# A change to a kernel

A Trainium2 kernel in Tile for eight cores. Each change is traced through the code before it is run; then its result is given, and at the end why.

## The inputs

From the reference program:

~~~python
kernel_name = 'mk_macaron_d1_jaxref_r4_8f3172'
~~~

The reference program's inputs, by name, type and shape, before any split over the cores:

~~~text
L0_attn_x: bfloat16 [2, 1024, 512]
L0_attn_w_qkv: bfloat16 [1536, 512]
L0_attn_w_out: bfloat16 [512, 512]
L0_attn_b_out: bfloat16 [512]
L0_ffn_gate_up_proj: bfloat16 [8, 704, 512]
L0_ffn_down_proj: bfloat16 [8, 512, 352]
L0_ffn_router_w: bfloat16 [8, 512]
~~~

## The kernel

This version passes the check below.

~~~python
from concourse import mybir, bass
from concourse.masks import make_identity, make_upper_triangular
from concourse.libnrt import PhysicalAddress, get_dma_mask_from_physical, logical_to_physical_core_id
from concourse.kernels.custom_comms.operand import DstId, remote_transfer
G8 = [list(range(8))]
BF = mybir.dt.bfloat16
F32 = mybir.dt.float32
I32 = mybir.dt.int32
ACT = mybir.ActivationFunctionType
ALU = mybir.AluOpType
AX = mybir.AxisListType
E, H, D = 8, 352, 512
W = 118
HS = (0, 118, 234)
C = 128
LIMIT = C
SCALE = float(32 ** -0.5)
SAFE = 40.0
UNSAFE_ABOVE = (SAFE / SCALE) ** 2
SHARD = ("core_a", "core_b", "hbm")
def input_shard_spec():
    return {
        "L0_attn_x": ("core_a", ("core_b", "hbm"), None),
        "L0_ffn_gate_up_proj": (SHARD, None, None),
        "L0_ffn_down_proj": (SHARD, None, None),
    }
def engine_split(arm, ranks, per):
    odd = arm.node_id_4 & 1
    base = arm.logical - arm.logical % 8
    ps = logical_to_physical_core_id(arm.logical, odd, trn_type="TRN2")
    taken, res = 0, []
    for r in ranks:
        pd = logical_to_physical_core_id(base + r, odd, trn_type="TRN2")
        free = get_dma_mask_from_physical(ps, pd) & ~taken
        mine = [e for e in range(16) if free >> e & 1][:per]
        assert len(mine) == per, (ps, pd, len(mine))
        m = sum(1 << e for e in mine)
        taken |= m
        res.append((r, PhysicalAddress.from_phys(pd), m))
    return res
def group4_send(tc, cc, sem, src_of, dst_of):
    for arm in tc.SwitchCoreId([mybir.EngineType.Pool]):
        me = arm.logical % 8
        grp = [me // 4 * 4 + i for i in range(4)]
        cc.remote_dma_fused([
            remote_transfer(
                dst_ids=[DstId(rid=pa.rid, pnc=pa.pnc)], dma_engine_mask=m,
                remote_sem=sem.sem, src=src_of(r % 4), dst=dst_of(me % 4))
            for r, pa, m in engine_split(arm, grp, 4)])
def kernel(tc, ins, outs):
    nc = tc.nc
    x_in = ins["L0_attn_x"]
    wqkv, wout, bout = ins["L0_attn_w_qkv"], ins["L0_attn_w_out"], ins["L0_attn_b_out"]
    gup, dpj, rw = ins["L0_ffn_gate_up_proj"], ins["L0_ffn_down_proj"], ins["L0_ffn_router_w"]
    out = outs[0]
    pid = nc.sync.partition_id()
    hg = pid % 4
    with tc.sbuf_pool(name="const", bufs=1) as cp, tc.sbuf_pool(name="work", bufs=2) as wp:
        guT = [cp.tile([128, 8, 4 * 2 * W], BF, name=f"guT{p}") for p in range(3)]
        dpT = [cp.tile([128, 8, 3 * 256], BF, name=f"dpT{i}") for i in range(2)]
        hA = [cp.tile([128, 4, 4, 128], BF, name=f"hA{t}") for t in range(2)]
        oA = [cp.tile([128, 4, 128], BF, name=f"oA{t}") for t in range(2)]
        gath = [cp.tile([128, 8, 512], BF, name=f"gath{i}") for i in range(2)]
        shared = [t[:] for t in guT + dpT + hA + oA + gath]
        coll_cm = tc.collective(replica_groups=G8, shared_outs=shared, sems=12)
        cc = coll_cm.__enter__()
        S_W, S_H, S_O, S_F, S_P = cc.sems[0:5], cc.sems[5:7], cc.sems[7:9], cc.sems[9:11], cc.sems[11]
        ld_cm = tc.sbuf_pool(name="ld", bufs=1)
        ld = ld_cm.__enter__()
        x0 = cp.tile([128, 2, 512], BF, name="x0")
        gp = [ld.tile([W, 2, 512], BF, name=f"gp{p}") for p in range(3)]
        dp0 = ld.tile([128, 4, 352], BF, name="dp0")
        rw0 = cp.tile([8, 512], BF, name="rw0")
        wq0 = ld.tile([128, 3, 512], BF, name="wq0")
        wo0 = ld.tile([128, 4, 512], BF, name="wo0")
        bo0 = cp.tile([1, 512], BF, name="bo0")
        xv = x_in[0].rearrange("(t p) d -> p t d", p=128)
        gv = gup[0].rearrange("(s h) d -> h s d", s=2)
        nc.sync.dma_start(out=x0[:, 0, :], in_=xv[:, 0, :])
        nc.scalar.dma_start(out=x0[:, 1, :], in_=xv[:, 1, :])
        nc.sync.dma_start(out=gp[0][:], in_=gv[HS[0]:HS[0] + W])
        nc.scalar.dma_start(out=rw0[:], in_=rw[:, :])
        for p in (1, 2):
            nc.sync.dma_start(out=gp[p][:], in_=gv[HS[p]:HS[p] + W])
        nc.sync.dma_start(out=dp0[:], in_=dpj[0].rearrange("(c p) h -> p c h", p=128))
        def late_loads():
            nc.gpsimd.tensor_copy(wq0[0:1, 0, 0:1], gu_mine[1][0:1, 0, 0, 0:1])
            nc.gpsimd.tensor_copy(wo0[0:1, 0, 0:1], gu_mine[1][0:1, 0, 0, 0:1])
            wq_v = wqkv[:, :].rearrange("(s r) d -> r s d", s=3)
            nc.sync.dma_start(out=wq0[:], in_=wq_v[bass.ds(hg * 128, 128)])
            nc.sync.dma_start(out=wo0[:], in_=wout[:, :].rearrange("(c p) d -> p c d", p=128))
            nc.sync.dma_start(out=bo0[:], in_=bout[:].rearrange("(a d) -> a d", a=1))
        ident = cp.tile([128, 128], BF, name="ident")
        make_identity(nc, ident[:])
        triu = cp.tile([128, 128], BF, name="triu")
        make_upper_triangular(nc, triu[:], val=1.0, diag=True)
        iota = cp.tile([128, C], BF, name="iota")
        nc.gpsimd.iota(iota[:], pattern=[[1, C]], base=1, channel_multiplier=0, allow_small_or_imprecise_dtypes=True)
        ones_row = cp.tile([1, 128], BF, name="ones_row")
        nc.vector.memset(ones_row[:], 1.0)
        ones_sq = cp.tile([128, 128], BF, name="ones_sq")
        nc.vector.memset(ones_sq[:], 1.0)
        mhalf = cp.tile([128, 1], F32, name="mhalf")
        nc.vector.memset(mhalf[:], -0.5)
        heads = cp.tile([128, 4], BF, name="heads")
        nc.vector.memset(heads[:], 0.0)
        for h in range(4):
            nc.vector.memset(heads[h * 32:(h + 1) * 32, h:h + 1], 1.0)
        gu_mine = [ld.tile([128, 4, 2, W], BF, name=f"gu_mine{p}") for p in range(3)]
        dp_mine = [ld.tile([128, 3, 256], BF, name=f"dp_mine{i}") for i in range(2)]
        for i in range(2):
            nc.vector.memset(dp_mine[i][:], 0.0)
        wqT = cp.tile([128, 4, 384], BF, name="wqT")
        woT = cp.tile([128, 4, 512], BF, name="woT")
        rwT = cp.tile([128, 4, 8], BF, name="rwT")
        res = [cp.tile([128, 512], F32, name=f"res{t}") for t in range(2)]
        acc = [cp.tile([128, 512], F32, name=f"acc{t}") for t in range(2)]
        fin = [cp.tile([128, 2, 256], BF, name=f"fin{i}") for i in range(2)]
        hT = cp.tile([128, 4, 256], BF, name="hT")
        hs = [cp.tile([128, 512], BF, name=f"h{t}") for t in range(2)]
        cw = [cp.tile([128, 8], F32, name=f"cw{t}") for t in range(2)]
        sel = [cp.tile([128, 8], BF, name=f"sel{t}") for t in range(2)]
        oh = [cp.tile([128, 8, C], BF, name=f"oh{t}") for t in range(2)]
        wo = [cp.tile([128, 8, C], BF, name=f"wo{t}") for t in range(2)]
        ohT = [cp.tile([128, 8, 128], BF, name=f"ohT{t}") for t in range(2)]
        keep = cp.tile([128, 1], F32, name="keep")
        def norm(src, h):
            st = wp.tile([128, 6], F32, name="bnst")
            nc.vector.bn_stats(out=st[:], in_=src)
            mv = wp.tile([128, 2], F32, name="mv")
            nc.vector.bn_aggr(out=mv[:], in_=st[:])
            ve = wp.tile([128, 1], F32, name="ve")
            nc.vector.tensor_scalar(ve[:], mv[:, 1:2], 1e-5, None, ALU.add)
            rs = wp.tile([128, 1], F32, name="rs")
            nc.gpsimd.tensor_tensor(rs[:], ve[:], mhalf[:], ALU.pow)
            nc.vector.tensor_scalar(h, src, mv[:, 0:1], rs[:], ALU.subtract, ALU.mult)
        def transpose4(dst, h, ps, tag):
            tp = ps.tile([128, 4, 128], BF, tag=tag, name="tph")
            for c in range(4):
                nc.tensor.transpose(tp[:, c, :], h[:, c * 128:(c + 1) * 128], ident[:])
            nc.vector.tensor_copy(dst, tp[:])
        def route(t, src, ps, tag, pertile):
            norm(src, hs[t][:])
            transpose4(hT[:, :, t * 128:(t + 1) * 128], hs[t], ps, tag)
            lp = ps.tile([128, 8], F32, tag=tag, name="lp")
            for c in range(4):
                nc.tensor.matmul(lp[:], hT[:, c, t * 128:(t + 1) * 128], rwT[:, c, :], start=c == 0, stop=c == 3)
            m8 = wp.tile([128, 8], F32, name="m8")
            nc.vector.max(m8[:], lp[:])
            nm = wp.tile([128, 1], F32, name="nm")
            nc.gpsimd.tensor_scalar(nm[:], m8[:, 0:1], -1.0, None, ALU.mult)
            mr = wp.tile([128, 8], F32, name="mr")
            nc.gpsimd.memset(mr[:], 3.0e38)
            nc.vector.tensor_copy(mr[:, 0:2], m8[:, 0:2])
            rp = wp.tile([128, 8], F32, name="rp")
            nc.vector.match_replace(rp[:], mr[:], lp[:], -3.0e38)
            nc.vector.tensor_tensor(sel[t][:], rp[:], lp[:], ALU.not_equal)
            ex = wp.tile([128, 8], F32, name="ex")
            nc.scalar.activation(ex[:], lp[:], ACT.Exp, bias=nm[:])
            sp = ps.tile([128, 8], F32, tag=tag, name="sp")
            before = 0 if pertile else t
            for u in range(before):
                nc.tensor.matmul(sp[:], ones_sq[:], sel[u][:], start=u == 0, stop=False)
            nc.tensor.matmul(sp[:], triu[:], sel[t][:], start=before == 0, stop=True)
            n = C // 2 if pertile else C
            ohv, wov = (a[t][:].rearrange("p a b -> p (a b)")[:, :8 * n].rearrange("p (a b) -> p a b", a=8) for a in (oh, wo))
            sl = wp.tile([128, 8], BF, name="sl")
            nc.vector.tensor_tensor(sl[:], sp[:], sel[t][:], ALU.mult)
            nc.vector.tensor_tensor(ohv, iota[:, :n].unsqueeze(1).to_broadcast([128, 8, n]), sl[:].unsqueeze(2).to_broadcast([128, 8, n]), ALU.is_equal)
            sm = wp.tile([128, 1], F32, name="sm")
            nc.vector.scalar_tensor_tensor(ex[:], ex[:], 1.0, sel[t][:], ALU.mult, ALU.mult, accum_out=sm[:])
            rc = wp.tile([128, 1], F32, name="rc")
            nc.vector.reciprocal(rc[:], sm[:])
            nc.vector.tensor_scalar(cw[t][:], ex[:], rc[:], 0.25, ALU.mult, ALU.mult)
            cwb = wp.tile([128, 8], BF, name="cwb")
            nc.vector.tensor_copy(cwb[:], cw[t][:])
            nc.gpsimd.tensor_tensor(wov, ohv, cwb[:].unsqueeze(2).to_broadcast([128, 8, n]), ALU.mult)
        def experts(psf, wf, wfb, base, pertile, on_sum):
            limit = C // 2 if pertile else LIMIT
            if pertile:
                hgt = [wfb.tile([128, 2, 8, C // 2], BF, name=f"hgt{c}") for c in range(4)]
            else:
                hg_ = [wfb.tile([128, 4, 4, C], BF, name=f"hg{i}") for i in range(2)]
            def picked(e, c):
                return hgt[c][:, :, e, :] if pertile else hg_[e // 4][:, c, e % 4, :]
            aT = [wfb.tile([128, 3, 2, C], BF, name=f"aT{i}") for i in range(4)]
            ysb = [[wfb.tile([128, 2, 256], BF, name=f"ysb{i}{j}") for j in range(4)] for i in range(2)]
            np_ = psf.tile([128, 2, 8], F32, tag="y", name="np")
            for t in range(2):
                nc.tensor.matmul(np_[:, t if pertile else 0, :], ones_sq[:], sel[t][:], start=t == 0 or pertile, stop=t == 1 or pertile)
            mxc = wf.tile([128, 1], F32, name="mxc")
            cnt = wf.tile([1, 1], I32, name="cnt")
            def gather_tile(t):
                for c in range(4):
                    g = psf.tile([128, 8, C // 2], F32, tag="gu", name="g", bufs=4)
                    nc.tensor.matmul(g[:].rearrange("p a b -> p (a b)"), hs[t][:, c * 128:(c + 1) * 128], oh[t][:].rearrange("p a b -> p (a b)")[:, :4 * C], start=True, stop=True)
                    if c % 2:
                        nc.vector.tensor_copy(hgt[c][:, t], g[:])
                    else:
                        nc.scalar.copy(hgt[c][:, t], g[:])
            if pertile:
                gather_tile(0)
                gather_tile(1)
            else:
                for i in range(2):
                    for c in range(4):
                        g = psf.tile([128, 4, C], F32, tag="gu", name="g", bufs=4)
                        for t in range(2):
                            nc.tensor.matmul(g[:].rearrange("p a b -> p (a b)"), hs[t][:, c * 128:(c + 1) * 128], oh[t][:, 4 * i:4 * i + 4, :].rearrange("p a b -> p (a b)"), start=t == 0, stop=t == 1)
                        if c % 2:
                            nc.vector.tensor_copy(hg_[i][:, c], g[:])
                        else:
                            nc.scalar.copy(hg_[i][:, c], g[:])
            if pertile:
                nc.vector.tensor_reduce(mxc[:], np_[:].rearrange("p a b -> p (a b)"), AX.X, ALU.max)
            else:
                nc.vector.tensor_reduce(mxc[:], np_[:, 0], AX.X, ALU.max)
            nc.vector.tensor_copy(cnt[:], mxc[0:1, :])
            nc.vector.tensor_scalar(keep[:], mxc[:], limit + 0.5, None, ALU.is_le)
            n = nc.values_load(cnt[:], min_val=0, max_val=256)
            with tc.If(n > limit):
                dense(base, wf, psf)
            def hidden(p, ep):
                gu = psf.tile([128, 2, 2, C], F32, tag="gu", name="gu", bufs=4)
                for e2 in range(2):
                    e = ep * 2 + e2
                    wg = guT[p][:, e, :].rearrange("q (c s w) -> q c s w", c=4, s=2)
                    for s in range(2):
                        for c in range(4):
                            nc.tensor.matmul(gu[:W, s, e2, :], wg[:, c, s, :], picked(e, c), start=c == 0, stop=c == 3)
                th = wf.tile([128, 2, C], F32, name="th")
                nc.scalar.activation(th[:W], gu[:W, 0], ACT.Tanh, scale=0.5)
                sg = wf.tile([128, 2, C], F32, name="sg")
                nc.vector.scalar_tensor_tensor(sg[:W], th[:W], 1.0, gu[:W, 0], ALU.add, ALU.mult)
                nc.vector.tensor_tensor(aT[ep][:W, p], sg[:W], gu[:W, 1], ALU.mult)
            def down(i, ep):
                y = psf.tile([128, 2, 256], F32, tag="y", name="y")
                for e2 in range(2):
                    e = ep * 2 + e2
                    wd = dpT[i][:, e, :].rearrange("q (p d) -> q p d", p=3)
                    for p in range(3):
                        nc.tensor.matmul(y[:, e2, :], aT[ep][:W, p, e2, :], wd[:W, p, :], start=p == 0, stop=p == 2)
                nc.scalar.copy(ysb[i][ep][:], y[:])
            accp = [psf.tile([128, 2, 256], F32, name=f"accp{t}", bufs=1) for t in range(2)]
            def scatter(i, t):
                for e in range(E):
                    nc.tensor.matmul(accp[t][:, i, :], ohT[t][:, e, :], ysb[i][e // 2][:, e % 2, :], start=e == 0, stop=e == 7)
            def scatter_tiles(i):
                for e in range(E):
                    for t in range(2):
                        r = slice(64 * t, 64 * t + 64)
                        nc.tensor.matmul(accp[t][:, i, :], ohT[0][r, e, :], ysb[i][e // 2][r, e % 2, :], start=e == 0, stop=e == 7)
            def combine_T():
                for t in range(2):
                    if t == 0 or not pertile:
                        tp = psf.tile([128, 8, 128], BF, tag="y", name="tpo")
                    for e in range(E):
                        if pertile:
                            nc.tensor.transpose(tp[64 * t:64 * t + 64, e, :], wo[t][:].rearrange("p a b -> p (a b)")[:, e * 64:e * 64 + 64], ident[:])
                        else:
                            nc.tensor.transpose(tp[:, e, :], wo[t][:, e, :], ident[:])
                    if not pertile:
                        nc.scalar.copy(ohT[t][:], tp[:])
                if pertile:
                    nc.scalar.copy(ohT[0][:], tp[:])
            if pertile:
                for p in range(3):
                    for ep in range(4):
                        hidden(p, ep)
                    if p == 0:
                        combine_T()
                for i in range(2):
                    for ep in range(4):
                        down(i, ep)
                for i in range(2):
                    scatter_tiles(i)
                for t in range(2):
                    on_sum(t, None, accp[t][:].rearrange("p a b -> p (a b)"))
            else:
                for ep in range(4):
                    for p in range(3):
                        hidden(p, ep)
                    if ep == 0:
                        combine_T()
                for i in range(2):
                    for ep in range(4):
                        down(i, ep)
                    for t in range(2):
                        scatter(i, t)
                        on_sum(t, i, accp[t][:, i, :])
        def dense(base, wf, psf):
            with tc.For_i(0, E, 1) as e:
                a = wf.tile([128, 3, 256], BF, name="ad", bufs=1)
                for p in range(3):
                    wg = guT[p][:, bass.ds(e, 1), :].rearrange("q a (c s w) -> q (a c) s w", c=4, s=2)
                    gu = psf.tile([128, 2, 256], F32, tag="gu", name="gud", bufs=4)
                    for s in range(2):
                        for c in range(4):
                            nc.tensor.matmul(gu[:W, s, :], wg[:, c, s, :], hT[:, c, :], start=c == 0, stop=c == 3)
                    th = wf.tile([128, 256], F32, name="thd", bufs=1)
                    nc.scalar.activation(th[:W], gu[:W, 0, :], ACT.Tanh, scale=0.5)
                    sg = wf.tile([128, 256], F32, name="sgd", bufs=1)
                    nc.vector.scalar_tensor_tensor(sg[:W], th[:W], 1.0, gu[:W, 0, :], ALU.add, ALU.mult)
                    nc.vector.tensor_tensor(a[:W, p, :], sg[:W], gu[:W, 1, :], ALU.mult)
                for t in range(2):
                    y = psf.tile([128, 2, 256], F32, tag="y", name="yd")
                    for i in range(2):
                        wd = dpT[i][:, bass.ds(e, 1), :].rearrange("q a (p d) -> q (a p) d", p=3)
                        for p in range(3):
                            nc.tensor.matmul(y[:, i, :], a[:W, p, t * 128:(t + 1) * 128], wd[:W, p, :], start=p == 0, stop=p == 2)
                    nc.vector.scalar_tensor_tensor(base[t][:], y[:].rearrange("p a b -> p (a b)"), cw[t][:, bass.ds(e, 1)], base[t][:], ALU.mult, ALU.add)
        hL = [cp.tile([128, 4, 128], BF, name=f"hL{t}") for t in range(2)]
        passed = cc.remote_sem_update_broadcast(S_P).ins
        with (
            tc.psum_pool(name="psf1", bufs=2) as psf,
            tc.sbuf_pool(name="wf1", bufs=3) as wf,
            tc.sbuf_pool(name="wfb1", bufs=1) as wfb,
        ):
            incs = []
            def send(i, dst, src):
                incs.append(cc.remote_dma_broadcast_einops(dst[:], src, remote_sem=S_W[i], repeat="R p f -> S p R f"))
            def gu_piece(p):
                for half in range(2):
                    tp = psf.tile([128, 2, 2, W], BF, tag="gu", name="tpg", bufs=4)
                    for c in range(2):
                        for s in range(2):
                            nc.tensor.transpose(tp[:, c, s, :], gp[p][:, s, (2 * half + c) * 128:(2 * half + c + 1) * 128], ident[:W, :W])
                    nc.scalar.copy(gu_mine[p][:, 2 * half:2 * half + 2], tp[:])
                send(p, guT[p], gu_mine[p][:].rearrange("q c s w -> q (c s w)"))
            gu_piece(0)
            tp = psf.tile([128, 4, 8], BF, tag="y", name="tpr")
            for c in range(4):
                nc.tensor.transpose(tp[:, c, :], rw0[:, c * 128:(c + 1) * 128], ident[:8, :8])
            nc.scalar.copy(rwT[:], tp[:])
            route(0, x0[:, 0, :], psf, "y", True)
            gu_piece(1)
            route(1, x0[:, 1, :], psf, "y", True)
            late_loads()
            gu_piece(2)
            for p in range(3):
                tp = psf.tile([128, 4, 128], BF, tag="gu", name="tpd", bufs=4)
                for t in range(4):
                    nc.tensor.transpose(tp[:W, t, :], dp0[:, t, HS[p]:HS[p] + W], ident[:])
                for i in range(2):
                    nc.scalar.copy(dp_mine[i][:W, p, :], tp[:W, 2 * i:2 * i + 2, :])
            for i in range(2):
                nc.vector.memset(dp_mine[i][0:2, 2, :], 0.0)
                send(3 + i, dpT[i], dp_mine[i][:].rearrange("q p d -> q (p d)"))
            for i in range(5):
                cc.wait_inc(S_W[i], incs[i], acquire=[(guT + dpT)[i][:]])
            cc.wait_inc(S_P, passed.remote_sem_inc(), acquire=[t[:] for t in hA + oA])
            for t in range(2):
                nc.gpsimd.tensor_copy(res[t][:], x0[:, t, :])
            sums = {}
            def first_sum(t, i, ps):
                sums[t] = ps
                if t == 0:
                    return
                with tc.manual_schedule(engines={mybir.EngineType.DVE}):
                    def add(t):
                        nc.vector.scalar_tensor_tensor(acc[t][:], sums[t], keep[:], res[t][:], ALU.mult, ALU.add)
                    def stats(t):
                        st = wf.tile([128, 6], F32, name="bnst1")
                        nc.vector.bn_stats(out=st[:], in_=acc[t][:])
                        mv = wf.tile([128, 2], F32, name="mv1")
                        nc.vector.bn_aggr(out=mv[:], in_=st[:])
                        ve = wf.tile([128, 1], F32, name="ve1")
                        nc.vector.tensor_scalar(ve[:], mv[:, 1:2], 1e-5, None, ALU.add)
                        rs = wf.tile([128, 1], F32, name="rs1")
                        nc.gpsimd.tensor_tensor(rs[:], ve[:], mhalf[:], ALU.pow)
                        return mv, rs
                    def scaled(t, mv, rs):
                        h = wf.tile([128, 512], BF, name="hln")
                        nc.vector.tensor_scalar(h[:], acc[t][:], mv[:, 0:1], rs[:], ALU.subtract, ALU.mult)
                        return h
                    def spread(t, h):
                        tp = psf.tile([128, 4, 128], BF, tag="y", name="tph")
                        for c in range(4):
                            nc.tensor.transpose(tp[:, c, :], h[:, c * 128:(c + 1) * 128], ident[:])
                        nc.scalar.copy(hL[t][:], tp[:])
                        src = hL[t][:].rearrange("p c t -> p (c t)")
                        group4_send(tc, cc, S_H[t], lambda r: src, lambda m: hA[t][:, m].rearrange("p c t -> p (c t)"))
                        cc.wait_inc(S_H[t], 16, acquire=[hA[t][:]])
                    add(0)
                    st0 = stats(0)
                    add(1)
                    h0 = scaled(0, *st0)
                    st1 = stats(1)
                    h1 = scaled(1, *st1)
                    spread(0, h0)
                    spread(1, h1)
            experts(psf, wf, wfb, res, True, first_sum)
            for c in range(4):
                tp = psf.tile([128, 7, 128], BF, tag="gu", name="tpw", bufs=4)
                for s in range(3):
                    nc.tensor.transpose(tp[:, s, :], wq0[:, s, c * 128:(c + 1) * 128], ident[:])
                for s in range(4):
                    nc.tensor.transpose(tp[:, 3 + s, :], wo0[:, s, c * 128:(c + 1) * 128], ident[:])
                nc.scalar.copy(wqT[:, c, :], tp[:, 0:3].rearrange("p a b -> p (a b)"))
                nc.scalar.copy(woT[:, c, :], tp[:, 3:7].rearrange("p a b -> p (a b)"))
        ld_cm.__exit__(None, None, None)
        qT = cp.tile([128, 2, 512], BF, name="qT")
        kT = cp.tile([128, 2, 512], BF, name="kT")
        va = cp.tile([128, 8, 4, 33], BF, name="va")
        nc.vector.memset(va[:, :, :, 32:33], 1.0)
        oT = [cp.tile([128, 4, 128], BF, name=f"oT{t}") for t in range(2)]
        def project(t, pss):
            ps = pss.tile([128, 512], F32, tag="m", name="pp", bufs=3)
            nc.tensor.matmul(ps[:], ones_row[:], bo0[:], start=True, stop=False)
            for g in range(4):
                nc.tensor.matmul(ps[:], oA[t][:, g, :], woT[:, g, :], start=False, stop=g == 3)
            nc.vector.tensor_tensor(res[t][:], ps[:], acc[t][:], ALU.add)
            route(t, res[t][:], pss, "r", False)
        with (
            tc.psum_pool(name="pss", bufs=2) as pss,
            tc.sbuf_pool(name="wa", bufs=2) as wa,
        ):
            def qk_half(t, i):
                ps = pss.tile([128, 512], F32, tag="sm", name="qk", bufs=3)
                for c in range(4):
                    nc.tensor.matmul(ps[:], wqT[:, c, i * 128:(i + 1) * 128], hA[t][:, :, c, :], start=c == 0, stop=c == 3)
                if i:
                    nc.scalar.copy(kT[:, t], ps[:])
                else:
                    nc.vector.tensor_copy(qT[:, t], ps[:])
            def v_half(t, jj):
                ps = pss.tile([128, 2, 128], F32, tag="sm", name="vp", bufs=3)
                for m in range(2):
                    for c in range(4):
                        nc.tensor.matmul(ps[:, m, :], hA[t][:, 2 * jj + m, c, :], wqT[:, c, 256:384], start=c == 0, stop=c == 3)
                nc.scalar.copy(va[:, t * 4 + 2 * jj:t * 4 + 2 * jj + 2, :, 0:32], ps[:].rearrange("p a (h d) -> p a h d", h=4))
            extra = {
                0: lambda: (qk_half(0, 1), qk_half(0, 0), v_half(0, 0), v_half(0, 1)),
                2: lambda: qk_half(1, 1),
                4: lambda: v_half(1, 0),
                6: lambda: v_half(1, 1),
                10: lambda: qk_half(1, 0),
                19: lambda: totals(0),
                22: lambda: joined(0, 0),
                23: lambda: joined(0, 1),
                24: lambda: joined(0, 2),
                25: lambda: (joined(0, 3), hand_over(0)),
            }
            osb = [wa.tile([128, 8, 2, 4, 2, 33], BF, name=f"osb{q}", bufs=1) for q in range(2)]
            ow = [wa.tile([128, 8, 4, 128], BF, name=f"ow{q}", bufs=1) for q in range(2)]
            em = {}
            def maxes(qc, kh, hp, qt):
                if (qc, kh, hp) not in em:
                    em[qc, kh, hp] = (wa.tile([128, 4, 2, 4], F32, name="mx", bufs=4), wa.tile([128, 4, 2, 4], F32, name="em", bufs=4))
                mx, e = em[qc, kh, hp]
                sms = []
                for h2 in range(2):
                    r = (hp * 2 + h2) * 32
                    sm = pss.tile([128, 4, 128], F32, tag="sm", name="sm", bufs=3)
                    nc.tensor.matmul(sm[:].rearrange("p a b -> p (a b)"), qT[r:r + 32, qc, qt * 128:(qt + 1) * 128], kT[r:r + 32, kh, :], start=True, stop=True)
                    sms.append(sm)
                for h2 in range(2):
                    nc.vector.tensor_reduce(mx[:, qt, h2, :], sms[h2][:], AX.X, ALU.max)
                if qt == 3:
                    nc.scalar.activation(e[:], mx[:], ACT.Exp, scale=-SCALE)
            def exps(qc, kt, hp):
                s = pss.tile([128, 2, 512], F32, tag="s", name="s")
                for h2 in range(2):
                    r = (hp * 2 + h2) * 32
                    nc.tensor.matmul(s[:, h2, :], kT[r:r + 32, kt // 4, kt % 4 * 128:kt % 4 * 128 + 128], qT[r:r + 32, qc, :], start=True, stop=True)
                p = wa.tile([128, 2, 512], BF, name="p", bufs=6)
                return s, p
            def pv(qc, kt, hp, p):
                o = pss.tile([128, 4, 2, 33], F32, tag="o", name="o", bufs=1)
                for qt in range(4):
                    for h2 in range(2):
                        nc.tensor.matmul(o[:, qt, h2, :], p[:, h2, qt * 128:(qt + 1) * 128], va[:, kt, hp * 2 + h2, :], start=True, stop=True)
                nc.scalar.copy(osb[qc][:, kt, hp], o[:])
            def weigh(qc, kt, hp, eng):
                ob = osb[qc][:, kt, hp]
                w = wa.tile([128, 4, 2], F32, name="w", bufs=6)
                eng.tensor_tensor(w[:], ob[:, :, :, 32], em[qc, kt // 4, hp][1][:, :, :, kt % 4], ALU.mult)
                dst = ow[qc][:, kt].rearrange("p t (h d) -> p t h d", h=4)[:, :, hp * 2:hp * 2 + 2, :]
                eng.tensor_tensor(dst, ob[:, :, :, 0:32], w[:].unsqueeze(3).to_broadcast([128, 4, 2, 32]), ALU.mult)
            prs = [wa.tile([128, 4, 128], F32, name=f"prs{q}", bufs=1) for q in range(2)]
            def totals(qc):
                lt = wa.tile([128, 4, 4], F32, name="lt")
                for hp in range(2):
                    nc.vector.tensor_reduce(lt[:, :, 2 * hp:2 * hp + 2], osb[qc][:, :, hp, :, :, 32].rearrange("p k t h -> p t h k"), AX.X, ALU.add)
                rl = wa.tile([128, 4, 4], F32, name="rl")
                nc.vector.reciprocal(rl[:], lt[:])
                rx = wa.tile([128, 4, 4, 32], BF, name="rx")
                nc.gpsimd.tensor_copy(rx[:], rl[:].unsqueeze(3).to_broadcast([128, 4, 4, 32]))
                pr = pss.tile([128, 4, 128], F32, tag="sm", name="prl", bufs=3)
                for qt in range(4):
                    nc.tensor.matmul(pr[:, qt, :], rx[:, qt].rearrange("p h d -> p (h d)"), ident[:], start=True, stop=True)
                nc.scalar.copy(prs[qc][:], pr[:])
            def joined(qc, qt):
                pj = pss.tile([128, 128], F32, tag="sm", name="pj", bufs=3)
                for kt in range(8):
                    nc.tensor.matmul(pj[:], ow[qc][:, kt, qt, :], ident[:], start=kt == 0, stop=kt == 7)
                nc.vector.tensor_tensor(oT[qc][:, qt], pj[:], prs[qc][:, qt], ALU.mult)
            def hand_over(qc):
                group4_send(tc, cc, S_O[qc], lambda r: oT[qc][:, r, :], lambda m: oA[qc][:, m, :])
                cc.wait_inc(S_O[qc], 16, acquire=[oA[qc][:]])
            lag = []
            def drain(n):
                while len(lag) > n:
                    qc, kt, hp, p = lag.pop(0)
                    pv(qc, kt, hp, p)
                    if hp == 0:
                        weigh(qc, kt, hp, nc.gpsimd)
                    if hp == 0 and kt % 4 == 3:
                        for k in range(kt - 3, kt + 1):
                            weigh(qc, k, 1, nc.vector if qc == 1 and kt == 7 else nc.gpsimd)
            with tc.manual_schedule(engines={mybir.EngineType.PE, mybir.EngineType.Activation}):
                step = 0
                for qc in range(2):
                    for kh in range(2):
                        for hp in (1, 0):
                            for j in range(4):
                                extra.pop(step, lambda: None)()
                                s, p = exps(qc, kh * 4 + j, hp)
                                maxes(qc, kh, 1 - hp, j)
                                nc.scalar.activation(p[:], s[:], ACT.Exp, scale=SCALE)
                                lag.append((qc, kh * 4 + j, hp, p))
                                drain(2)
                                step += 1
                drain(0)
                totals(1)
                for qt in range(4):
                    joined(1, qt)
            hand_over(1)
        with tc.psum_pool(name="psp", bufs=2) as pss:
            project(0, pss)
            project(1, pss)
        ov = out[:, :, :].rearrange("b s d -> (b s) d").rearrange("(r t p) d -> p r t d", p=128, t=2)
        with (
            tc.psum_pool(name="psf2", bufs=2) as psf,
            tc.sbuf_pool(name="wf2", bufs=3) as wf,
            tc.sbuf_pool(name="wfb2", bufs=1) as wfb,
        ):
            def second_sum(t, i, ps):
                nc.vector.scalar_tensor_tensor(fin[i][:, t, :], ps, keep[:], res[t][:, i * 256:(i + 1) * 256], ALU.mult, ALU.add)
                if t == 1:
                    inc = cc.remote_dma_broadcast_einops(gath[i][:], fin[i][:].rearrange("p t d -> p (t d)"), remote_sem=S_F[i], repeat="R p f -> S p R f")
                    cc.wait_inc(S_F[i], inc, acquire=[gath[i][:]])
                    for u in range(2):
                        eng = nc.sync if u else nc.scalar
                        eng.dma_start(out=ov[:, :, u, i * 256:(i + 1) * 256], in_=gath[i][:].rearrange("p r (t d) -> p r t d", t=2)[:, :, u, :])
            experts(psf, wf, wfb, res, False, second_sum)
        coll_cm.__exit__(None, None, None)
~~~

## The check

Each version is built for the chip and then run in the instruction-level simulator with its race detector on. The run must end, and the outputs must be finite and agree with the reference within bounds. A version can fail by a data race, a semaphore race, a deadlock, NaN or inf, wrong values, a read of memory that it has not written, or a refusal by the build. The simulator fills memory that was never written with NaN and refuses most reads of bytes that still belong to an earlier tile. Tile gives a tile its slot at its first write; tiles of one tag take their slots in the order in which the code first writes them, while other ready work may be reordered; a deadlock over slots is found when the kernel is built.

## Change 1, to the kernel above

~~~diff
--- before.py
+++ after.py
@@ -416,7 +416,7 @@
             tc.sbuf_pool(name="wa", bufs=2) as wa,
         ):
             def qk_half(t, i):
-                ps = pss.tile([128, 512], F32, tag="sm", name="qk", bufs=3)
+                ps = pss.tile([128, 512], F32, tag="o", name="qk")
                 for c in range(4):
                     nc.tensor.matmul(ps[:], wqT[:, c, i * 128:(i + 1) * 128], hA[t][:, :, c, :], start=c == 0, stop=c == 3)
                 if i:
@@ -424,7 +424,7 @@
                 else:
                     nc.vector.tensor_copy(qT[:, t], ps[:])
             def v_half(t, jj):
-                ps = pss.tile([128, 2, 128], F32, tag="sm", name="vp", bufs=3)
+                ps = pss.tile([128, 2, 128], F32, tag="o", name="vp")
                 for m in range(2):
                     for c in range(4):
                         nc.tensor.matmul(ps[:, m, :], hA[t][:, 2 * jj + m, c, :], wqT[:, c, 256:384], start=c == 0, stop=c == 3)
@@ -435,11 +435,11 @@
                 4: lambda: v_half(1, 0),
                 6: lambda: v_half(1, 1),
                 10: lambda: qk_half(1, 0),
-                19: lambda: totals(0),
-                22: lambda: joined(0, 0),
-                23: lambda: joined(0, 1),
-                24: lambda: joined(0, 2),
-                25: lambda: (joined(0, 3), hand_over(0)),
+                20: lambda: totals(0),
+                24: lambda: joined(0, 0),
+                25: lambda: joined(0, 1),
+                26: lambda: joined(0, 2),
+                27: lambda: (joined(0, 3), hand_over(0)),
             }
             osb = [wa.tile([128, 8, 2, 4, 2, 33], BF, name=f"osb{q}", bufs=1) for q in range(2)]
             ow = [wa.tile([128, 8, 4, 128], BF, name=f"ow{q}", bufs=1) for q in range(2)]
@@ -451,13 +451,11 @@
                 sms = []
                 for h2 in range(2):
                     r = (hp * 2 + h2) * 32
-                    sm = pss.tile([128, 4, 128], F32, tag="sm", name="sm", bufs=3)
+                    sm = pss.tile([128, 4, 128], F32, tag="sm", name="sm")
                     nc.tensor.matmul(sm[:].rearrange("p a b -> p (a b)"), qT[r:r + 32, qc, qt * 128:(qt + 1) * 128], kT[r:r + 32, kh, :], start=True, stop=True)
                     sms.append(sm)
                 for h2 in range(2):
                     nc.vector.tensor_reduce(mx[:, qt, h2, :], sms[h2][:], AX.X, ALU.max)
-                if qt == 3:
-                    nc.scalar.activation(e[:], mx[:], ACT.Exp, scale=-SCALE)
             def exps(qc, kt, hp):
                 s = pss.tile([128, 2, 512], F32, tag="s", name="s")
                 for h2 in range(2):
@@ -466,7 +464,7 @@
                 p = wa.tile([128, 2, 512], BF, name="p", bufs=6)
                 return s, p
             def pv(qc, kt, hp, p):
-                o = pss.tile([128, 4, 2, 33], F32, tag="o", name="o", bufs=1)
+                o = pss.tile([128, 4, 2, 33], F32, tag="o", name="o")
                 for qt in range(4):
                     for h2 in range(2):
                         nc.tensor.matmul(o[:, qt, h2, :], p[:, h2, qt * 128:(qt + 1) * 128], va[:, kt, hp * 2 + h2, :], start=True, stop=True)
@@ -486,28 +484,35 @@
                 nc.vector.reciprocal(rl[:], lt[:])
                 rx = wa.tile([128, 4, 4, 32], BF, name="rx")
                 nc.gpsimd.tensor_copy(rx[:], rl[:].unsqueeze(3).to_broadcast([128, 4, 4, 32]))
-                pr = pss.tile([128, 4, 128], F32, tag="sm", name="prl", bufs=3)
+                pr = pss.tile([128, 4, 128], F32, tag="o", name="prl")
                 for qt in range(4):
                     nc.tensor.matmul(pr[:, qt, :], rx[:, qt].rearrange("p h d -> p (h d)"), ident[:], start=True, stop=True)
                 nc.scalar.copy(prs[qc][:], pr[:])
             def joined(qc, qt):
-                pj = pss.tile([128, 128], F32, tag="sm", name="pj", bufs=3)
+                pj = pss.tile([128, 128], F32, tag="o", name="pj")
                 for kt in range(8):
                     nc.tensor.matmul(pj[:], ow[qc][:, kt, qt, :], ident[:], start=kt == 0, stop=kt == 7)
                 nc.vector.tensor_tensor(oT[qc][:, qt], pj[:], prs[qc][:, qt], ALU.mult)
             def hand_over(qc):
                 group4_send(tc, cc, S_O[qc], lambda r: oT[qc][:, r, :], lambda m: oA[qc][:, m, :])
                 cc.wait_inc(S_O[qc], 16, acquire=[oA[qc][:]])
+            def exp_max(qc, kh, hp):
+                mx, e = em[qc, kh, hp]
+                nc.scalar.activation(e[:], mx[:], ACT.Exp, scale=-SCALE)
             lag = []
             def drain(n):
                 while len(lag) > n:
                     qc, kt, hp, p = lag.pop(0)
                     pv(qc, kt, hp, p)
-                    if hp == 0:
+                    g, j = qc * 2 + kt // 4, kt % 4
+                    if hp == 1:
+                        if g > 0:
+                            weigh((g - 1) // 2, (g - 1) % 2 * 4 + j, 1, nc.gpsimd)
+                    else:
                         weigh(qc, kt, hp, nc.gpsimd)
-                    if hp == 0 and kt % 4 == 3:
-                        for k in range(kt - 3, kt + 1):
-                            weigh(qc, k, 1, nc.vector if qc == 1 and kt == 7 else nc.gpsimd)
+                        if (qc, kt) == (1, 7):
+                            for k in range(4, 8):
+                                weigh(1, k, 1, nc.vector)
             with tc.manual_schedule(engines={mybir.EngineType.PE, mybir.EngineType.Activation}):
                 step = 0
                 for qc in range(2):
@@ -519,8 +524,11 @@
                                 maxes(qc, kh, 1 - hp, j)
                                 nc.scalar.activation(p[:], s[:], ACT.Exp, scale=SCALE)
                                 lag.append((qc, kh * 4 + j, hp, p))
+                                if step % 4 == 1 and step > 4:
+                                    exp_max((step - 2) // 16, (step - 2) // 8 % 2, (step - 2) // 4 % 2)
                                 drain(2)
                                 step += 1
+                exp_max(1, 1, 1)
                 drain(0)
                 totals(1)
                 for qt in range(4):
~~~

### Trace

1. Hunks in order.
 - `qk_half`, `v_half`: PSUM tag "sm" (bufs=3) becomes tag "o" (pool default 2).
 - `extra`: `totals(0)` moves 19→20, `joined(0, 0..3)` 22–25→24–27, and `hand_over(0)` 25→27.
 - `maxes`: "sm" drops to 2 bufs, and the Exp into `e` is removed.
 - `pv`: "o" goes from 1 to 2 bufs.
 - `totals`, `joined`: `prl` and `pj` move to "o".
 - New `exp_max` holds the removed Exp.
 - `drain`: hp=1 weighs are spread over the next hp=1 group, with the last four on DVE.
 - Main loop: `exp_max` at `step % 4 == 1 and step > 4`, and `exp_max(1, 1, 1)` after the loop.

2. PSUM space. The "s" tile is [128, 2, 512] F32, or 4096 bytes, so 2 banks × 2 bufs = 4. "sm" is [128, 4, 128] F32 = 2048 bytes, 1 bank × 2 = 2. In "o" the largest tiles are `qk` and `prl` at 2048 bytes, `o` is 4·2·33·4 = 1056, `vp` 1024 and `pj` 512; so 1 bank × 2 = 2. The sum is 8 of 8 banks, as before (3+4+1). No use inside this `pss` still says `bufs=3` for "sm" or `bufs=1` for "o", so the tags are consistent. `project` runs in the separate pool "psp".

3. Does `exp_max` name the right key each time? Group n covers steps 4n..4n+3. The loop runs hp in (1, 0), and `maxes(qc, kh, 1 - hp, j)` fills hp 0 first and then hp 1. Step 5: 3 gives (0,0,0), filled at steps 0–3. Step 9: 7 gives (0,0,1), filled at 4–7. Step 13: 11 gives (0,1,0). Step 17: 15 gives (0,1,1). Step 21: 19 gives (1,0,0). Step 25: 23 gives (1,0,1). Step 29: 27 gives (1,1,0). The key (1,1,1), filled at steps 28–31, is left for the call after the loop. All eight keys are covered once, each after all four qt and both h2 columns of `mx`.

4. Is every `em` tile written in the code before a weigh reads it? A read traced ahead of its write would meet NaN fill or bytes that still belong to an earlier tile. `drain(2)` at step s handles entry s−2, after the `exp_max` line of that step.
 - hp=0: entry 4 at step 6 reads (0,0,0), written at step 5. Entry 12 at step 14 reads (0,1,0), written at 13. Entry 20 at 22 reads (1,0,0), written at 21. Entry 28 at 30 reads (1,1,0), written at 29.
 - hp=1: entry 8 (qc 0, kt 4, so g=1, j=0) at step 10 calls `weigh(0, 0, 1)`, whose (0,0,1) was written at 9. Entry 16 (g=2) at 18 calls `weigh(0, 4, 1)`, with (0,1,1) written at 17. Entry 24 (g=3) at 26 calls `weigh(1, 0, 1)`, with (1,0,1) written at 25.
 - End: entries 30 and 31 stay in `lag`; `exp_max(1, 1, 1)` precedes `drain(0)`, so `weigh(1, 4..7, 1)` after entry 31 finds its tile.
 Each margin is one step, and each holds.

5. Are all sixteen (kt, hp) weighs still made per qc? Qc 0, hp 1: kt 0–3 at entries 8–11 and kt 4–7 at entries 16–19. Qc 1, hp 1: kt 0–3 at entries 24–27 and kt 4–7 under `(qc, kt) == (1, 7)`. The `g > 0` guard skips entries 0–3, for which there is no earlier group. The hp=0 weighs are direct. The set is complete without repeats, and `osb` for each was copied by a `pv` at least one entry earlier or the same one.

6. Moved consumers. `totals(0)` at step 20 reads all of `osb[0]` column 32; the last writer is entry 15, copied at step 17. `joined(0, 0)` at step 24 reads `ow[0]` for all kt; the last write is `weigh(0, 7, 1)` at entry 19, step 21. With the old step 22 that would also have been later in code, so the new place is only looser. `prs[0]` is copied at step 20, before the multiply at 24. `hand_over(0)` at 27 follows `joined(0, 3)` in the same lambda, so all four columns of `oT[0]` exist in the code. Its wait count 16 and semaphore are untouched.

7. Slot reuse in "mx" and "em", 4 bufs each, eight tiles. The fifth `mx` is first written at step 16, and the first was last read by Exp at step 5. The fifth `em` is written at step 21; the first was last read by `weigh(0, 3, 0)`, entry 7, step 9. The sixth (25) needs (0,0,1), finished at step 13. The seventh (29) needs (0,1,0), finished at step 17. The eighth, after the loop, needs (0,1,1), finished at step 21. First writes of `em` occur in key order. No tile waits for a later instruction.

8. Deadlock: PE and Activation are held in code order. Could "o" with two slots and mixed users close a cycle? Step 0: `qk(0,1)` and `qk(0,0)` take both slots; `v_half(0, 0)` waits for the `kT` copy, first on Activation and dependent only on PE matmuls already issued; `v_half(0, 1)` waits for the DVE copy to `qT`, likewise. Step 2: `qk_half(1, 1)` and then `pv` of entry 0 wait for the two `va` copies or the next `kT` copy, all earlier in Activation order. Step 20: `prl` needs a slot freed by an earlier `pv` copy, and `rx` from GpSimd, whose `lt` needs only step-17 copies. Weighs ahead of it on GpSimd need `exp_max` calls at or before step 17. Steps 24–27: each `pj` waits on a `pv` copy or a DVE multiply, which needs `prs` from step 20. All edges point backwards in code.

9. "sm" with two slots: the two matmuls of step s wait for the two DVE reduces of step s−1, which need only their own matmuls and an `mx` slot (step 7). Activation's `exp_max` at step 5 waits on reduces from step 3, whose matmuls PE issued before step 5. PE at step 6 needs the "s" slot of step 4, freed by an Exp ahead of that `exp_max`. The tail is the same: `exp_max(1,1,1)` needs step-31 reduces, and PE is already past them. The `p` tag has 6 bufs with at most three tiles outstanding.

10. Later inputs and legality. `kT[:, 1]` (step 2) precedes step 8, `va` 4–7 (steps 4, 6) precede entry 8, and `qT[:, 1]` (step 10) precedes step 16. DVE weighs read only SBUF. GpSimd still never reads PSUM: `weigh` uses `osb`, `em`, `w` and `ow`. Accumulation groups: `pj` alone accumulates across matmuls, and sits alone in its bank as a live tile; the groups in `o`, `vp` and `prl` finish one after another. The Trainium skill's PSUM page warns that a second open group's `first_mm` clears a bank's bits; two live tiles are in two banks here, so none is open at once.

11. Weighing. The arithmetic is unchanged; only order and slot sharing move. The riskiest new access is the weigh's read of `em` one step after its delayed Exp, closed by `if step % 4 == 1 and step > 4:` standing before `drain(2)`, and at the tail by `exp_max(1, 1, 1)` before `drain(0)`. A remaining doubt is a builder refusal over shared slots, but every wait traced points backwards. The forecast is a pass.

Verdict before the run: it passes the check (chance of passing: 92 in 100).

### Result

The version passed the check.

## Why change 1 passed

A near version read memory that it had not written, or went out of bounds:

~~~text
concourse.bass_interp.WorkerFailure: Worker process crashed during simulation: 1 (exit code 1), 2 (exit code 1), 3 (exit code 1), 4 (exit code 1), 5 (exit code 1), 6 (exit code 1), 7 (exit code 1), 8 (exit code 1)
Worker 1 raised RuntimeError: Attempt to read data for sbuf tensor ow0_2011 (id: 155) accessed memory that's potentially conflicting with
- gu_mine2_161 (line 109, id: 35)
(The other workers' errors are in this exception's `raised`, and on stderr.)
~~~

From that version to this one:

~~~diff
--- before.py
+++ after.py
@@ -436,9 +436,9 @@
                 6: lambda: v_half(1, 1),
                 10: lambda: qk_half(1, 0),
-                19: lambda: totals(0),
-                22: lambda: joined(0, 0),
-                23: lambda: joined(0, 1),
-                24: lambda: joined(0, 2),
-                25: lambda: (joined(0, 3), hand_over(0)),
+                20: lambda: totals(0),
+                24: lambda: joined(0, 0),
+                25: lambda: joined(0, 1),
+                26: lambda: joined(0, 2),
+                27: lambda: (joined(0, 3), hand_over(0)),
             }
             osb = [wa.tile([128, 8, 2, 4, 2, 33], BF, name=f"osb{q}", bufs=1) for q in range(2)]
@@ -505,9 +505,10 @@
                     qc, kt, hp, p = lag.pop(0)
                     pv(qc, kt, hp, p)
-                    if hp == 0:
+                    g, j = qc * 2 + kt // 4, kt % 4
+                    if hp == 1:
+                        if g > 0:
+                            weigh((g - 1) // 2, (g - 1) % 2 * 4 + j, 1, nc.gpsimd)
+                    else:
                         weigh(qc, kt, hp, nc.gpsimd)
-                        g, j = kt // 4, kt % 4
-                        if qc * 2 + g > 0:
-                            weigh((qc * 2 + g - 1) // 2, (g + 1) % 2 * 4 + j, 1, nc.gpsimd)
                         if (qc, kt) == (1, 7):
                             for k in range(4, 8):
~~~

The easiest break is `joined(0, 0)` reading `ow[0][:, kt, qt, :]` before all sixteen weighs of query half 0 are written. `extra.pop(step, lambda: None)()` runs before `drain(2)`, which at step s handles entry s−2.

The near version issued hp=1 weighs only with hp=0 entries. Those for kt 4–7 came with entries 20–23, at steps 22–25, while `joined(0, 0)` ran at the head of step 22. Heads 2 and 3 of kt 4–7 in `ow0` had no writer yet, so some of those bytes still belonged to `gu_mine2`, from the closed `ld` pool. The message names `ow0` and `gu_mine2` but not the instruction; `joined` is its only reader, so the kt=4 matmul of `joined(0, 0)` is likely.

Now `if hp == 1:` with `weigh((g - 1) // 2, (g - 1) % 2 * 4 + j, 1, nc.gpsimd)` writes kt 4–7 at entries 16–19, steps 18–21. `joined(0, 0)` stands at step 24. By the code, the moved `joined` steps with the near drain would still leave kt 6 and 7 unwritten at step 24 (not run).

The deciding rule comes from the code and the message: a read of a tile's bytes traced before their first write in that tile finds another tile's bytes or memory that was never written.

On a chip. No chip run of this version is shown, and a pass in the simulator leaves that open.

The trace in hindsight. The forecast was right. Step 6 decided it: `weigh(0, 7, 1)` at entry 19, step 21, stands before `joined(0, 0)` at step 24, and step 6 rightly saw that step 22 would also have been enough. Step 11 named the `em` read as riskiest; the near run broke at `ow`, which step 6 had closed.

Step 10 is false where it says "`pj` alone accumulates across matmuls": `qk` also accumulates over four matmuls, and `vp` in two groups of four. They run one group after another, so its conclusion stands.

The pass settles the doubt over "a builder refusal over shared slots". No step rested on a left-out line.

To carry over. When deferred writes are spread over later entries of a lagged loop, compute the step of the last write and compare it with the step of the first full read, counting which runs first within a step.
